# A change to a kernel

A Trainium2 kernel in raw Bass. Each change is traced through the code before it is run; then its result is given, and at the end why.

## The inputs

From the reference program:

~~~python
kernel_name = 'mk_gnn_resnorm_d1_gnn_r32_89f8e5'
_drawn_inputs = setup_inputs
def setup_inputs(seed: int=0):
    np.random.seed(seed)
    _w = jnp.asarray
    def _rec_inputs():
        import jax
        import jax.numpy as jnp
        _gk = jax.random.key(seed)
        x = -0.0002117 + 1 * jax.random.normal(jax.random.fold_in(_gk, 1), (10000, 512), jnp.float32)
        src = jax.random.randint(jax.random.fold_in(_gk, 2), (10000,), 0, 10000, jnp.int32)
        dst = jnp.minimum((10000 * jax.random.uniform(jax.random.fold_in(_gk, 3), (10000,)) ** 2.0).astype(jnp.int32), 9999)
        _o = jnp.argsort(dst, stable=True)
        src = src[_o]
        dst = dst[_o]
        return (x, src, dst)
    x, src, dst = _rec_inputs()
    def _L0_gnn_setup():
        import jax, jax.numpy as jnp
        import numpy as np
        from functools import partial
        N_NODES = 50000
        N_EDGES = 5000
        D = 512
        N_LAYERS = 8
        LN_EPS = 1e-05
        def _layer_norm(x, g, b):
            mu = jnp.mean(x, axis=-1, keepdims=True)
            var = jnp.mean(jnp.square(x - mu), axis=-1, keepdims=True)
            return (x - mu) * jax.lax.rsqrt(var + LN_EPS) * g + b
        key = jax.random.key(seed)
        ks = jax.random.split(key, 4)
        features = jax.random.normal(ks[0], (N_NODES, D), dtype=jnp.float32)
        src = jax.random.randint(ks[1], (N_EDGES,), 0, N_NODES, dtype=jnp.int64)
        dst = jax.random.randint(ks[2], (N_EDGES,), 0, N_NODES, dtype=jnp.int64)
        Ws = jax.random.normal(ks[3], (N_LAYERS, D, D), dtype=jnp.float32) * (1.0 / np.sqrt(D))
        bs = jnp.zeros((N_LAYERS, D), dtype=jnp.float32)
        ln_g = jnp.ones((N_LAYERS, D), dtype=jnp.float32)
        ln_b = jnp.zeros((N_LAYERS, D), dtype=jnp.float32)
        return {'features': features, 'src': src, 'dst': dst, 'Ws': Ws, 'bs': bs, 'ln_g': ln_g, 'ln_b': ln_b}
    _L0_gnn_all = _L0_gnn_setup()
    _L0_gnn_in = {k: v for k, v in _L0_gnn_all.items() if k in ('Ws', 'bs', 'ln_g', 'ln_b')}
    del _L0_gnn_all
    return {'x': x, 'src': src, 'dst': dst, 'L0_gnn_Ws': _L0_gnn_in['Ws'], 'L0_gnn_bs': _L0_gnn_in['bs'], 'L0_gnn_ln_g': _L0_gnn_in['ln_g'], 'L0_gnn_ln_b': _L0_gnn_in['ln_b']}
def setup_inputs(seed=0):
    import zlib
    import numpy as np
    out = dict(_drawn_inputs(seed))
    spreads = {'L0_gnn_bs': (0.0, 0.1), 'L0_gnn_ln_g': (1.0, 0.2), 'L0_gnn_ln_b': (0.0, 0.1)}
    factors = {}
    for name, (base, spread) in spreads.items():
        noise = np.random.default_rng([zlib.crc32(name.encode()), seed]).standard_normal(out[name].shape)
        drawn = base * np.exp(spread * noise) if base else spread * noise
        out[name] = jnp.asarray(drawn.astype(out[name].dtype))
    for name, factor in factors.items():
        out[name] = (out[name] * factor).astype(out[name].dtype)
    return out
~~~

## The kernel

This version passes the check below. Parts that the changes do not touch are left out, as marked.

~~~python
import concourse.bass as bass
from concourse import mybir
from contextlib import ExitStack
N = 10000
E = 10000
D = 512
LAYERS = 8
EPS = 1e-5
P = 128
KB = D // P
ET = P - 1
NE = 80
NR = 80
PADDED = NR * P
GS = 5
UN = 2 * GS
AHEAD = 3
FS = 8
# ... lines 19 to 21 left out
SETS = LEVELS + 2
NC = 2 * SETS
SLACK = 768
# ... lines 25 to 31 stand in the diff
CE = CT * P
CH = NE // CT
HT = 16
G = 4
# ... lines 36 to 40 left out
LC = LAYERS - 1
KINDS = 5
# ... lines 43 to 47 left out
def done(n):
    return n + PRIME
# ... lines 50 to 55 left out
def copy_no(a):
    return [q for q in range(LOOKUPS * CH) if not straight(q)][a]
def build(nc, x, src, dst, dst_prev, dst_row, Ws, bs, ln_g, ln_b, out):
# ... lines 59 to 65 stand in the diff
    ctx = ExitStack()
    with ctx:
        def sb(n, s, d=f32):
            return ctx.enter_context(nc.sbuf_tensor(n, s, d))
        def sem(n):
            return ctx.enter_context(nc.semaphore(n))
        agg_t = sb("agg_t", [P, KB, PADDED])
# ... lines 73 to 77 left out
        b_rows = sb("b_rows", [P, D], f32r)
        b_raw = w_raw
        with nc.sbuf_tensor("rows", [P, UN, D], f32) as gathered:
            rows = gathered
        s_hi = sb("s_hi", [P, 2, KB, P], f32r)
        s_lo = sb("s_lo", [P, 2, KB, P], f32r)
        sb("rows_rest", [P, UN - 5, D])
        co_vec_t = sb("constant_vectors", [P, D], f32r)
        made = [rows[:, 4, :], rows[:, 5, :]]
        gam, bet = rows[:, 6, :], rows[:, 7, :]
        with nc.sbuf_tensor("sel", [P, GS, P], f32) as selections:
            sel = selections
        sb("sel_first", [P, GS - TRIO, P])
        co_fac_t = sb("constant_factors", [P, TRIO, P], f32r)
        iota = sb("iota", [P, P])
        ones_w = sb("ones_w", [P, P], f32r)
        negm = sb("negm", [2, 1])
        idx = sb("idx", [P, 2, NT + UN], i32)
# ... lines 96 to 102 left out
        slot = sb("slot", [P, UN + 2], i32)
        quads_t = slot[0:1, UN:UN + 2]
# ... lines 105 to 110 left out
        ps_y = [ctx.enter_context(nc.psum_tensor(f"ps_y{i}", [P, D], f32)) for i in range(2)]
        ps_z = ctx.enter_context(nc.psum_tensor("ps_z", [P, D], f32))
        ps_l = [ps_g[:, 2 * i:2 * i + 2, :, :].rearrange("p a k n -> p (a k n)") for i in range(2)]
# ... lines 114 to 120 stand in the diff
        def view(flat, shape, d):
            if d is not f32:
                flat = flat.bitcast(d)
# ... lines 124 to 130 left out
        def words(shape, d):
            size = 1
            for n in shape[1:]:
                size *= n
            return size * (2 if d is bf16 else 4) // 4
# ... lines 136 to 143 left out
        rows_f = rows[:, :, :].rearrange("p a n -> p (a n)")
# ... lines 145 to 169 left out
        only, mixed, plain = part([NR, P]), part([NR, P]), part([NR, P])
# ... lines 171 to 174 left out
        before = part([NR, NC])
# ... lines 176 to 217 left out
        after, Space.at = Space.at, spot
# ... lines 219 to 225 left out
        after, Space.at = Space.at, spot
# ... lines 227 to 289 left out
        fh_ok = sem("row_factors_high_made")
        fl_ok = sem("row_factors_low_made")
        vh_ok = sem("row_vectors_high_made")
# ... lines 293 to 299 stand in the diff
        co_tick = sem("constant_ticks")
        hot_ok = sem("one_hots_made")
        hist_ok = sem("histograms_done")
# ... lines 303 to 333 left out
        tick = sem("pool_ticks")
        g_in = [sem(f"rows_gathered{k}") for k in range(UN)]
        sel_ok = sem("selection_made")
# ... lines 337 to 352 left out
        dve_tick = sem("dve_ticks")
# ... lines 354 to 360 left out
        pe_tick = sem("pe_ticks")
# ... lines 362 to 377 left out
        def within(value, low, high):
            return nc.s_assert_within(value, low, high,
                                      skip_runtime_bounds_check_because="ranks and counts of N nodes and E edges bound it")
        def layer_counts(eng, L, earlier=None):
# ... lines 382 to 391 stand in the diff
            return within(first + group * size, 0, NT - size)
        def column(eng, t, first_row):
            row = eng.value_load(q0[0:1, bass.ds(t, 1)], min_val=SLACK, max_val=ROWS)
# ... lines 395 to 400 stand in the diff
        TAIL = N - FULL * P
        QUADS = NR // GX
        TILES = [(t, P if t < FULL else TAIL) for t in range(FULL + 1)]
# ... lines 404 to 409 left out
        def _(sp):
# ... lines 411 to 414 left out
            for tile, table in ((p_b, bs), (p_g, ln_g), (p_z, ln_b)):
                sp.dma_start(tile, table[0:LC, :]).then_inc(prm_in, 16)
            for n in range(4):
                sp.dma_start(w_ring[n], Ws[1, n * P:(n + 1) * P, :]).then_inc(uw_in[n], 16)
# ... lines 419 to 429 stand in the diff
                             zero_row.unsqueeze(1).to_broadcast([P, ROWS // P, D])).then_inc(h_clear, 16)
            clear(hbufs[0])
# ... lines 432 to 436 left out
            for n in range(4, KB * LC):
# ... lines 438 to 441 left out
            sp.wait_ge(u_mm, KB * LC)
            for n in range(KB):
                sp.dma_start(w_ring[n], Ws[0, n * P:(n + 1) * P, :]).then_inc(w0_in, 16)
            clear(hbufs[1])
            sp.wait_ge(vh_ok, 1)
            for n in (0, 3):
                kinds = min(3, KINDS - n)
                sp.dma_start(vec_d[1:LAYERS, n:n + kinds, :], v_hi[:, 0:kinds, :].bitcast(f32)).then_inc(vec_st, 16)
            sp.wait_ge(vl_ok, 1)
            for n in (0, 3):
                kinds = min(3, KINDS - n)
                sp.dma_start(vec_d[1:LAYERS, KINDS + n:KINDS + n + kinds, :], v_lo[:, 0:kinds, :].bitcast(f32)).then_inc(vec_st, 16)
# ... lines 454 to 458 left out
            sp.dma_start(sums_d.unsqueeze(0), s_row).then_inc(sums_st, 16)
            sp.wait_ge(sums_st, 16)
# ... lines 461 to 467 stand in the diff
            sp.wait_ge(vec_st, 64)
            sp.wait_ge(h_clear, 32)
            sp.wait_ge(lay_ok, 1)
            sp.wait_ge(q0_ok, 1)
            rb = place(sp, 3, ROWS)
# ... lines 473 to 478 left out
            counts = layer_counts(sp, 0)
            for L in range(LAYERS):
                pairs, its, _, pb, ib, _ = counts
                base = pb * 2
                first_row = rb if L > 0 else qb
# ... lines 484 to 488 left out
                sp.wait_ge(agg_ok, done(ib * UN + its * UN))
# ... lines 490 to 492 left out
                if L + 1 < LAYERS:
                    counts = layer_counts(sp, L + 1, counts)
                if L + 1 < LAYERS:
                    for q in range(2):
                        weights(L + 1, q)
                    with sp.Fori(0, pairs) as pair:
# ... lines 499 to 508 left out
            def load(q):
                sp.dma_start(agg_t[:, :, bass.ds(q * D, D)],
                             x[bass.ds(q * D, D), :].rearrange("(k p) n -> p k n", p=P)).then_inc(x_in, 16)
# ... lines 512 to 519 left out
            sp.wait_ge(lo_ok, done(base + pairs * 2 + 2))
# ... lines 521 to 524 left out
            sp.dma_start(final_rows(FULL, TAIL), x[FULL * P:N, :]).then_inc(x_in, 16)
# ... lines 526 to 530 left out
        def _(pool):
# ... lines 532 to 588 left out
            def scaled(out, values, offset, size):
                link(g.tensor_scalar(out, values, offset, 1.0 / size, ALU.add, ALU.mult))
# ... lines 591 to 595 left out
            scaled(at_f[:, 0:1], ends[:, SETS - 2:SETS - 1], float(-(ET // 2)), ET)
            scaled(at_f[:, 1:2], co_edges, float(ET // 2), ET)
            whole(at_f[:, 0:2])
            link(g.memset(at_f[:, 2:3], 0.0))
            link(g.tensor_scalar(at_f[:, 3:4], co_all, float(SLACK + 1), None, ALU.add))
# ... lines 601 to 604 left out
            for n, (sums, all_co) in enumerate(((up_to, co_all), (ends, co_edges))):
                less(num_f[:, n, 1:4], sums[:, SETS:SETS + 1].to_broadcast([1, 3]), all_co.to_broadcast([1, 3]))
                less(num_f[:, n, 4:LAYERS], sums[:, SETS + 1:NC], all_co.to_broadcast([1, SETS - 1]))
# ... lines 608 to 611 left out
            link(g.tensor_scalar(rem_f[:, 0:1], at_f[:, 0:1], float(ET), None, ALU.mult))
            less(rem_f[:, 0:1], ends[:, SETS - 2:SETS - 1], rem_f[:, 0:1])
            link(g.tensor_tensor(rem_f[:, 1:2], num_f[:, 0, 1:2], num_f[:, 2, 1:2], ALU.add))
            link(g.tensor_tensor(rem_f[:, 0:1], rem_f[:, 0:1], rem_f[:, 1:2], ALU.add))
            link(g.tensor_scalar(num_f[:, 0, 0:1], rem_f[:, 0:1], 1.0, None, ALU.add))
            less(rem_f[:, 0:1], at_f[:, 1:2], at_f[:, 0:1])
# ... lines 618 to 627 stand in the diff
            link(g.tensor_scalar(pre_f[:, 0, :], pre_f[:, 0, :], 256.0, None, ALU.mult))
            link(g.tensor_tensor(pre_f[:, 0, :], pre_f[:, 0, :], num_f[:, 0, :], ALU.add))
            link(g.tensor_copy(lay_t[:, :], pre_f[:, 0, :]))
            link(g.tensor_scalar(num_f[:, 0, LAYERS - 1:LAYERS], num_f[:, 0, LAYERS - 1:LAYERS], float(PAIRS_MIN), None,
# ... lines 632 to 650 left out
            def turn(L, table, ib, group, landed=None):
                i = ib * UN + group * UN
                for k in range(UN):
                    if k % GS == 0:
                        pool.wait_ge(ix_ok, ib * 2 + group * 2 + (L * 2 + k // GS + 1))
                        pool.sem_inc(tick, 1)
                        pool.wait_ge(agg_ok, done(i + k - GS))
                        pool.sem_inc(tick, 1)
                    if 6 <= k < 6 + TRIO and L > 0:
                        pool.wait_ge(co_st[k - 6], landed * 16 + 16)
                        pool.sem_inc(tick, 1)
# ... lines 662 to 679 stand in the diff
                pool.wait_ge(hi_ok, done(j + 1))
                pool.sem_inc(tick, 1)
                g.tensor_tensor(s_lo[:, k, :, :], agg_t[:, :, bass.ds(c * P, P)], s_hi[:, k, :, :].bitcast(f32),
                                ALU.subtract).then_inc(lo_ok, 1)
            def inverse(j, k):
                pool.wait_ge(mv_ok, done(j + 1))
                pool.sem_inc(tick, 1)
# ... lines 687 to 689 left out
            def w_stage(pairs, pb):
                base, nb = pb * 2, pairs * 2
                low(base, 0, 0)
                low(base + 1, 1, 1)
                with pool.Fori(0, pairs - 1) as pair:
# ... lines 695 to 700 left out
            def stored(n):
                for k in range(2):
                    pool.wait_ge(h_st[k], 16 + n * 8)
# ... lines 704 to 711 stand in the diff
                    pool.wait_ge(agg_ok, done(ib * UN + its * UN))
# ... lines 713 to 720 stand in the diff
            pool.wait_ge(rank_in, 16)
            def gather(t, n):
                if t >= FS:
                    pool.wait_ge(f_sum, t - FS + 1)
                g.indirect_dma_start(out=rows[0:n, t % FS, :], out_offset=None, in_=hbufs[(LAYERS - 1) % 2][:, :],
                                     in_offset=bass.IndirectOffsetOnAxis(ap=idx_f[0:n, t:t + 1], axis=0))\
# ... lines 727 to 729 left out
            for q, (first, last) in enumerate(GROUPS):
                for t, n in TILES[first + FS:last + FS]:
                    gather(t, n)
                own = places(q)
                pool.wait_ge(f_ve, q + 1)
                g.tensor_tensor(f_rstd[:, own], f_var[:, own], mhalf[:, :].to_broadcast([P, own.stop - own.start]),
                                ALU.pow).then_inc(f_rs, 1)
        @block.vector
        def _(dve):
# ... lines 739 to 746 left out
            v.memset(ones_w[:, :].bitcast(f32), 1.0).then_inc(v_step, 1)
            v.memset(b_rows[:, :].bitcast(f32), 0.0).then_inc(v_step, 1)
# ... lines 749 to 766 left out
            for n, high, low in ((2, dst_hi, None), (0, src_hi, src_lo)):
                for c in range(NE // HT):
                    own, packs = slice(c * HT, c * HT + HT), slice(c * HT // G, (c + 1) * HT // G)
# ... lines 770 to 785 left out
            v.tensor_copy(b_rows[0:2, :], w_raw[0:2, 1, :]).then_inc(bh_ok, 1)
# ... lines 787 to 792 left out
            v.tensor_scalar(valid, node_i, float(N), None, ALU.is_lt).then_inc(v_step, 1)
# ... lines 794 to 814 left out
            def mask(q):
                n, c = divmod(q, CH)
                low = src_lo_t if n in BY_SRC else dst_lo_t
                own = slice(c * CE, c * CE + CE)
# ... lines 819 to 826 left out
                v.tensor_tensor(masked[:, q % 2, :], seen, low[:, own], ALU.mult).then_inc(mk_ok, 1)
            def take(q):
                n, c = divmod(q, CH)
                own = slice(c * CT, c * CT + CT)
# ... lines 831 to 843 left out
                v.tensor_copy(look[:, KEPT[n], own], ps_r[q % 2][:, 0:CT]).then_inc(fl_ev, 1)
# ... lines 845 to 881 left out
            def rank_step(c):
                if c == 0:
# ... lines 884 to 887 left out
                    v.tensor_tensor(cls[:, SETS + 1:NC, :], scans[:, 1:SETS, :],
                                    mixed.unsqueeze(1).to_broadcast([NR, SETS - 1, P]), ALU.mult).then_inc(v_step, 1)
# ... lines 890 to 1026 left out
            for c in range(CH):
# ... lines 1028 to 1030 left out
                own = slice(c * CT, c * CT + CT)
# ... lines 1032 to 1059 left out
            def indices(L, t, half):
                table = idx_h if L > 0 else idx_now
                v.tensor_copy(slot[:, half * GS:half * GS + GS], table[:, bass.ds(t, GS)]).then_inc(ix_ok, 1)
# ... lines 1063 to 1065 left out
            rb = place(dve, 3, ROWS)
# ... lines 1067 to 1077 left out
            v.tensor_copy(at_t[0:1, 2:3], q0[0:1, bass.ds(first_tile, 1)]).then_inc(q0_ok, 1)
# ... lines 1079 to 1084 left out
            with dve.Fori(0, groups) as group:
                t = group * GS
                for k in range(GS):
# ... lines 1088 to 1090 left out
                    dve.sem_inc(dve_tick, 1)
# ... lines 1092 to 1126 left out
            def zero_tail(at):
                v.tensor_copy(agg_t[:, :, bass.ds(at * P, 2 * P)],
                              zcol[:, :].unsqueeze(2).to_broadcast([P, KB, 2 * P])).then_inc(v_tail, 1)
            def sum_stage(L, its, pb, ib, nb, constants):
                base = pb * 2
                dve.wait_ge(lo_ok, done(base))
                dve.sem_inc(dve_tick, 1)
                zero_tail(nb - 2)
                v.memset(agg_t[:, :, 0:1], 0.0).then_inc(zero_ok, 1)
                if L == 0:
# ... lines 1137 to 1139 left out
                    v.tensor_copy(agg_t[:, :, bass.ds(within(rb - qb, 0, PADDED - 1), 1)], zcol[:, :].unsqueeze(2)).then_inc(zero_ok, 1)
                tile, first_row = (first_mixed, rb) if L > 0 else (first_tile, qb)
                def tiles():
                    with dve.Fori(0, its) as group:
                        t = tile_at(tile, group, UN)
                        i = ib * UN + group * UN
                        for k in range(UN):
# ... lines 1147 to 1149 left out
                            dve.sem_inc(dve_tick, 1)
                            dve.wait_ge(ev_ok, done(i + k + 1))
                            col = agg_t[:, :, bass.ds(r0, 1)]
                            v.tensor_tensor(col, ps_a[k % GS][:, :, 0:1], col, ALU.add).then_inc(edge_ok, 1)
                            if k % GS == GS - 1:
                                indices(L, t + k // GS * GS + UN, k // GS)
                def chunk(q):
                    if q == 0:
                        dve.wait_ge(y_ok, done(base))
                        dve.sem_inc(dve_tick, 1)
                    dve.wait_ge(raw_in[q % 2], (L * 2 + q // 2 - 1) * 16)
                    dve.sem_inc(dve_tick, 1)
# ... lines 1162 to 1165 left out
                def bias():
                    dve.wait_ge(b_in, (L + 1) * 16)
                    dve.sem_inc(dve_tick, 1)
                    v.tensor_copy(b_rows[0:2, :], b_raw[0:2, 0, :]).then_inc(bh_ok, 1)
                    dve.wait_ge(bh_ok, L + 1)
                    v.scalar_tensor_tensor(b_rows[0:2, :], b_rows[0:2, :].bitcast(f32), negm[:, :], b_raw[0:2, 0, :],
                                           ALU.mult, ALU.add).then_inc(b_ok, 1)
                if L > 0:
# ... lines 1174 to 1185 stand in the diff
                    dve.wait_ge(ix_ok, ib * 2 + its * 2 + (L * 2 + 2))
                    dve.wait_ge(sel_ok, ib * UN + its * UN + (L + 1) * AHEAD)
                    dve.sem_inc(dve_tick, 1)
                    first_tiles(L + 1)
            def centre(j, k):
# ... lines 1191 to 1193 left out
                dve.sem_inc(dve_tick, 1)
# ... lines 1195 to 1197 left out
                dve.sem_inc(dve_tick, 1)
                v.scalar_tensor_tensor(ps_t[k], ps_y[k][:, :], mv[:, k, 0:1], gam,
                                       ALU.subtract, ALU.mult).then_inc(t_ok, 1)
            def scale(j, k):
                dve.wait_ge(t_ok, done(j + 1))
                dve.sem_inc(dve_tick, 1)
# ... lines 1204 to 1206 left out
            def w_stage(L, pairs, pb):
                base, nb = pb * 2, pairs * 2
                dve.wait_ge(gb_in, (L + 1) * 32)
                dve.sem_inc(dve_tick, 1)
                centre(base, 0)
                with dve.Fori(0, pairs - 1) as pair:
# ... lines 1213 to 1218 left out
                scale(base + nb - 1, 1)
            first_tiles(0)
            counts = layer_counts(dve, 0)
# ... lines 1222 to 1229 stand in the diff
            def add(t, n):
                dve.wait_ge(hf_in[t % FS], 16 * (t // FS + 1))
                own = final_rows(t, n)
                v.tensor_tensor(own, own, rows[0:n, t % FS, :], ALU.add).then_inc(f_sum, 1)
# ... lines 1234 to 1239 left out
            def shift(q):
                own = places(q)
                dve.wait_ge(f_rs, q + 1)
                v.scalar_tensor_tensor(f_shift[:, own], f_mean[:, own, 0], -1.0, f_rstd[:, own],
# ... lines 1244 to 1246 left out
            for t, n in TILES:
# ... lines 1248 to 1252 left out
                for q, end in enumerate(ENDS[:-2]):
# ... lines 1254 to 1259 left out
        def _(act):
# ... lines 1261 to 1289 left out
            a.activation(c_cols.rearrange("p k (l n) -> p k l n", n=9)[:, :, :, 0],
                         ps_z[:, 0:KB * LC].rearrange("p (k l) -> p k l", l=LC), ACT.Copy).then_inc(cz_ok, 1)
            for q in range((LEVELS + 1) * CH, LOOKUPS * CH):
                if q == (LEVELS + 2) * CH:
                    act.wait_ge(u_mm, KB * LC)
                    act.wait_ge(lb_in, 48)
                    a.activation(l_u, ps_z[0:LC, :], ACT.Copy).then_inc(u_ev, 1)
# ... lines 1297 to 1312 left out
            with act.Fori(0, groups) as group:
                t = group * GS
                for k in range(GS):
                    r0 = column(act, t + k, SLACK)
# ... lines 1317 to 1320 left out
                    a.activation(s_row[0:1, bass.ds(r0 + 1, P - 1)], ps_a[k][0:1, 0, 1:P], ACT.Copy).then_inc(ss_ev, 1)
# ... lines 1322 to 1331 left out
            qb, rb = place(act, 2, ROWS), place(act, 3, ROWS)
            def constant_trio(L, n, g):
                row = trio_row(rb, g)
                def store(k):
                    hold(co_h, done(n * TRIO + k + 1))
                    act.dma_start(hbufs[L % 2][bass.ds(row + k * P, P), :], co_out[:, k, :]).then_inc(co_st[k], 16)
                for k in range(TRIO):
                    hold(co_pe, n * TRIO + k + 1)
                    hold(co_st[k], n * 16 + 16)
                    a.activation(co_out[:, k, :], ps_co[k], ACT.Gelu).then_inc(co_h, 1)
# ... lines 1342 to 1350 stand in the diff
                act.wait_ge(zero_ok, L + 2)
                tile, first_row = (first_mixed, rb) if L > 0 else (first_tile, qb)
                with act.Fori(0, its) as group:
                    t = tile_at(tile, group, UN)
                    for k in range(UN):
                        i = ib * UN + group * UN
                        r0 = column(act, t + k, first_row)
                        hold(agg_ok, done(i + k + 1))
                        hold(ev_ok, done(i + k))
                        a.activation(agg_t[:, :, bass.ds(r0 + 1, P - 1)], ps_a[k % GS][:, :, 1:P], ACT.Copy)\
                         .then_inc(ev_ok, 1)
            def high(j, c, k):
                hold(y_ok, done(j - 1))
                a.activation(s_hi[:, k, :, :], agg_t[:, :, bass.ds(c * P, P)], ACT.Copy).then_inc(hi_ok, 1)
            def gelu(j, j_pair, k, last, at):
# ... lines 1366 to 1368 left out
                if last:
                    hold(h_ok, done(j + 1))
                    act.dma_start(hbufs[(LAYERS - 1) % 2][at, :], made[k]).then_inc(h_st[k], 16)
            def w_stage(L, pairs, its, pb, ib):
                base, nb = pb * 2, pairs * 2
                hold(b_ok, done(L + 1))
                hold(y_ok, done(base - 1))
                hold(ev_ok, done(ib * UN + its * UN))
                hold(edge_ok, done(ib * UN + its * UN))
                for n in range(3):
                    high(base + n, n, n % 2)
                with act.Fori(0, pairs - 2) as pair:
                    c = pair * 2
                    for k in range(2):
                        j = base + c
                        high(j + k + 3, c + k + 3, 1 - k)
                        gelu(j + k, j, k, L + 1 == LAYERS, bass.ds(within(rb + (c + k) * P, 0, ROWS - P), P))
                high(base + nb - 1, nb - 1, 1)
                for n in range(4, 0, -1):
                    gelu(base + nb - n, base + nb - n - n % 2, n % 2, L + 1 == LAYERS,
# ... lines 1389 to 1397 stand in the diff
                w_stage(L, pairs, its, pb, ib)
            def add_eps(q):
                own = places(q)
                act.wait_ge(f_mv, GROUPS[q][1])
                a.activation(f_var[:, own], f_mean[:, own, 1], ACT.Copy, bias=EPS).then_inc(f_ve, 1)
            def result(q):
                act.wait_ge(f_sh, q + 1)
                for t, n in TILES[GROUPS[q][0]:GROUPS[q][1]]:
                    k, own = t % (2 * FS), final_rows(t, n)
                    a.activation(own, own, ACT.Identity, bias=f_shift[0:n, k:k + 1], scale=f_rstd[0:n, k:k + 1])\
# ... lines 1408 to 1414 left out
        def _(pe):
            mm = nc.tensor.matmul
# ... lines 1417 to 1423 left out
            def count(c, high, low_of, acc, ready):
                pe.wait_ge(hot_ok, ready + 2 * c + 2)
                for t in range(c * HT, c * HT + HT):
                    m = mm(acc[0:NR, 0:P], high[:, t // G, :, t % G], low_of(t), start=t == 0, stop=t == NE - 1)
# ... lines 1428 to 1495 left out
            def multiply(n):
# ... lines 1497 to 1500 left out
                mm(ps_z[0:LC, :], c_cols[:, n % KB, at:at + LC], w_ring[n % 4], start=n == 0,
                   stop=n == KB * LC - 1).then_inc(u_mm, 1)
# ... lines 1503 to 1532 left out
            def row_starts():
                pe.wait_ge(sums_ok, 1)
                mm(ps_y[1][0:NR, 0:NC], before_p[0:NR, 0:NR], row_sums, start=True, stop=False)
                mm(ps_y[1][0:NR, 0:NC], ones[0:NR, 0:NR], row_past, start=False, stop=True).then_inc(pre_ok, 1)
                mm(ps_y[1][0:NR, 16:16 + NC], ones[0:NR, 0:NR], row_sums, start=True, stop=True).then_inc(pre_ok, 1)
# ... lines 1538 to 1540 left out
            def places(n):
                marks = keep[:, n * SETS:n * SETS + SETS, :].rearrange("p a b -> p (a b)")
                mm(ps_y[1][:, 0:SETS * NE], before_b, marks, start=True, stop=True).then_inc(place_ok, 1)
                mm(ps_z[:, 0:SETS * NE], ones_b, marks, start=True, stop=True).then_inc(place_ok, 1)
# ... lines 1545 to 1555 left out
            for c in range(CH):
                k = c % 2
                for j in range(CT):
# ... lines 1559 to 1561 left out
                    mm(ps_f[0][:, 0:4 * NE].rearrange("p (a b) -> p a b", b=NE), put_lo[:, pack, :, j % G],
                       put_v[:, pack, 0:4, :, j % G], start=t == 0, stop=t == NE - 1)
                    m = mm(ps_f[1][:, 0:3 * NE].rearrange("p (a b) -> p a b", b=NE), put_lo[:, pack, :, j % G],
# ... lines 1565 to 1567 left out
            mm(ps_f[2][:, 0:NE], upto_b, new_b, start=True, stop=True)
            mm(ps_f[3][0:1, 0:NE], ones_b[:, 0:1], new_b, start=True, stop=True).then_inc(rel_ok, 1)
            pe.wait_ge(lay_ok, 1)
            groups = place(pe, 4, NE // GS)
            with pe.Fori(0, groups) as group:
                for k in range(GS):
                    t = group * GS
# ... lines 1575 to 1590 stand in the diff
                        i = ib * UN + group * UN
                        pe.wait_ge(sel_ok, i + (L * AHEAD + k + 1))
                        pe.sem_inc(pe_tick, 1)
                        pe.wait_ge(g_in[k], (ib + group + 1) * 16)
                        pe.sem_inc(pe_tick, 1)
                        for b in range(KB):
                            m = mm(ps_a[k % GS][:, b, :], rows[:, k, b * P:(b + 1) * P], sel[:, k % GS, :],
                                   start=True, stop=True)
                        m.then_inc(agg_ok, 1)
            def bridge(L, pb):
                pe.wait_ge(b_ok, done(L + 1))
                pe.sem_inc(pe_tick, 1)
                pe.wait_ge(t_ok, done(pb * 2 - 1))
                pe.sem_inc(pe_tick, 1)
                for _ in range(BRIDGE):
                    mm(ps_y[0][:, :], ones_w[:, :], b_rows[:, :], start=True, stop=True)
            def w_stage(L, pairs, pb):
                base = pb * 2
                pe.wait_ge(w_ok, done(L * KB + KB))
                pe.sem_inc(pe_tick, 1)
                pe.wait_ge(b_ok, done(L + 1))
                pe.sem_inc(pe_tick, 1)
                with pe.Fori(0, pairs) as pair:
                    c = pair * 2
                    for k in range(2):
                        j = base + c
                        pe.wait_ge(t_ok, done(j + k - 1))
                        pe.sem_inc(pe_tick, 1)
                        mm(ps_y[k][:, :], ones_w[:, :], b_rows[:, :], start=True, stop=False)
                        pe.wait_ge(hi_ok, done(j + k + 1))
                        pe.sem_inc(pe_tick, 1)
                        for b in range(KB):
                            mm(ps_y[k][:, :], s_hi[:, k, b, :], w_hi[:, b, :], start=False, stop=False)
                            mm(ps_y[k][:, :], s_hi[:, k, b, :], w_lo[:, b, :], start=False, stop=False)
                        pe.wait_ge(lo_ok, done(j + k + 1))
                        pe.sem_inc(pe_tick, 1)
                        for b in range(KB):
                            m = mm(ps_y[k][:, :], s_lo[:, k, b, :], w_hi[:, b, :], start=False, stop=b == KB - 1)
# ... lines 1629 to 1637 stand in the diff
                bridge(L, pb)
                w_stage(L, pairs, pb)
def kernel(x, src, dst, L0_gnn_Ws, L0_gnn_bs, L0_gnn_ln_g, L0_gnn_ln_b):
# ... lines 1641 to 1643 left out
    def tiles(e):
        flat = np.full(NE * ET, N, e.dtype)
        flat[:E] = e
        laid = np.full((P, NE), N, e.dtype)
        laid[:ET] = flat.reshape(NE, ET).T
        return laid
    arrays = {"in_x": np.ascontiguousarray(x), "in_src": tiles(np.asarray(src)), "in_dst": tiles(np.asarray(dst)),
              "in_dst_prev": tiles(np.roll(np.append(np.asarray(dst), np.asarray(dst).dtype.type(N)), 1)[:E]),
# ... lines 1652 to 1655 left out
    args = [nc.dram_tensor(k, v.shape, mybir.dt.from_np(v.dtype), kind="ExternalInput").ap()
            for k, v in arrays.items()]
    args.append(nc.dram_tensor("out_0", (N, D), f32, kind="ExternalOutput").ap())
    build(nc, *args)
    return run(nc, [arrays], core_ids=[0]).results[0]["out_0"]
~~~

## The check

Each version is built for the chip and then run in the instruction-level simulator with its race detector on. The run must end, and the outputs must be finite and agree with the reference within bounds. A version can fail by a data race, a semaphore race, a deadlock, NaN or inf, wrong values, a read of memory that it has not written, or a refusal by the build. The simulator fills memory that was never written with NaN and refuses most reads of bytes that still belong to an earlier tile.

## Change 1, to the kernel above

~~~diff
--- before.py
+++ after.py
@@ -25,7 +25,9 @@
 ROWS = PADDED + 1024
 NT = NE + UN
 TRIO = 3
-ITS_MIN, PAIRS_MIN, TRIOS_MIN = 1, 3, 2
+DUO = 2 * TRIO
+AHEAD_ROWS = DUO * P
+ITS_MIN, PAIRS_MIN, DUOS_MIN = 1, 3, 1
 BRIDGE = 9
 PRIME = 8
 CT = 8
@@ -59,7 +61,7 @@
     hbufs = [nc.dram_tensor(f"h_rows{i}", (ROWS, D), f32).ap() for i in range(2)]
     rank_d = nc.dram_tensor("node_rows", (P, NR), i32).ap()
     sums_d = nc.dram_tensor("constant_sums", (PADDED,), f32).ap()
-    coef_d = nc.dram_tensor("row_factors", (KINDS, LC, SLACK + PADDED), f32).ap()
+    coef_d = nc.dram_tensor("row_factors", (KINDS, LC, AHEAD_ROWS + SLACK + PADDED), f32).ap()
     vec_d = nc.dram_tensor("row_vectors", (LAYERS, 2 * KINDS, D), f32).ap()
     abc_d = nc.dram_tensor("variance_terms", (LC, 3), f32).ap()
     outs_d = nc.dram_tensor("out_degrees", (PADDED, COLS), f32).ap()
@@ -114,7 +116,9 @@
         ps_f = [ps_g[:, i, :, :].rearrange("p k n -> p (k n)") for i in range(GS)]
         ps_r = [ps_f[4][:, 0:CT], ps_y[0][:, 0:CT]]
         ps_co = [ps_y[0][:, :], ps_y[1][:, :], ps_f[3]]
-        co_out, co_vec, co_fac = rows[:, 6:9, :], co_vec_t[0:2 * KINDS, :], co_fac_t[0:2 * KINDS, :, :]
+        co_out = rows[:, 6:9, :]
+        co_vec = [co_vec_t[h * 32:h * 32 + 2 * KINDS, :] for h in range(2)]
+        co_fac = [co_fac_t[h * 32:h * 32 + 2 * KINDS, :, :] for h in range(2)]
         ps_t = [ps_z[:, :], ps_f[4]]
         class Space:
             at = 0
@@ -293,7 +297,7 @@
         vl_ok = sem("row_vectors_low_made")
         fac_st = sem("row_factors_stored")
         fill_st = sem("row_factors_filled")
-        co_in = sem("constant_factors_in")
+        co_in = [sem(f"constant_factors_in{h}") for h in range(2)]
         co_pe = sem("constant_products_done")
         co_h = sem("constant_gelu_done")
         co_st = [sem(f"constant_rows_stored{k}") for k in range(TRIO)]
@@ -382,10 +386,10 @@
             word = eng.value_load(lay_t[0:1, L:L + 1], min_val=0, max_val=(1 << 21) - 1)
             pairs = within(word & 255, 0, NR // 2 - PAIRS_MIN) + PAIRS_MIN
             its = within((word >> 8) & 255, 0, NE // UN - ITS_MIN) + ITS_MIN
-            trios = within(word >> 16, 0, N // (TRIO * P) + 1 - TRIOS_MIN) + TRIOS_MIN if L > 0 else 0
+            duos = within(word >> 16, 0, N // (DUO * P) + 1 - DUOS_MIN) + DUOS_MIN if L > 0 else 0
             if earlier is None:
-                return pairs, its, trios, 0, 0, 0
-            return (pairs, its, trios) + tuple(earlier[n] + earlier[n + 3] for n in range(3))
+                return pairs, its, duos, 0, 0, 0
+            return (pairs, its, duos) + tuple(earlier[n] + earlier[n + 3] for n in range(3))
         def place(eng, n, most):
             return eng.value_load(at_t[0:1, n:n + 1], min_val=SLACK if n in (2, 3) else 0, max_val=most)
         def tile_at(first, group, size):
@@ -395,6 +399,8 @@
             return within(row - first_row, 0, PADDED - P)
         def trio_row(rb, g):
             return within(rb - (g + 1) * (TRIO * P), 0, SLACK + PADDED - TRIO * P)
+        def factor_row(rb, g):
+            return within(rb - (g + 1) * (TRIO * P) + AHEAD_ROWS, 0, AHEAD_ROWS + SLACK + PADDED - TRIO * P)
         def both(factors):
             return factors.bitcast(f32r).unsqueeze(0).to_broadcast([2, KINDS, TRIO * P])
         FULL = N // P
@@ -419,11 +425,12 @@
             sp.wait_ge(rows_clear, 1)
             sp.wait_ge(v_step, 10)
             for n in range(2):
-                sp.dma_start(coef_d[n * 3:n * 3 + 2, :, 0:SLACK].rearrange("a l (b n) -> (a l) b n", b=2),
-                             b_rows[32:32 + 2 * LC, 0:SLACK // 2].bitcast(f32).unsqueeze(1).to_broadcast([2 * LC, 2, SLACK // 2]))\
+                sp.dma_start(coef_d[n * 3:n * 3 + 2, :, 0:AHEAD_ROWS + SLACK].rearrange("a l (b n) -> (a l) b n", b=4),
+                             b_rows[32:32 + 2 * LC, 0:SLACK // 2].bitcast(f32).unsqueeze(1).to_broadcast([2 * LC, 4, SLACK // 2]))\
                   .then_inc(fill_st, 16)
             sp.dma_start(coef_d[2, :, :].rearrange("l (p n) -> p l n", n=P),
-                         ones_w[0:(SLACK + PADDED) // P, :].bitcast(f32).unsqueeze(1).to_broadcast([(SLACK + PADDED) // P, LC, P]))\
+                         ones_w[0:(AHEAD_ROWS + SLACK + PADDED) // P, :].bitcast(f32).unsqueeze(1)
+                         .to_broadcast([(AHEAD_ROWS + SLACK + PADDED) // P, LC, P]))\
               .then_inc(fill_st, 16)
             def clear(h):
                 sp.dma_start(h.rearrange("(a p) n -> p a n", p=P),
@@ -461,7 +468,7 @@
             sp.dma_start(row_s, sums_d.rearrange("(p n) -> p n", n=NR)).then_inc(sums_in, 16)
             for n, made_ok, halves in ((0, fh_ok, fac_hi), (3, fl_ok, fac_lo)):
                 sp.wait_ge(made_ok, 2)
-                sp.dma_start(coef_d[n:n + 2, :, SLACK:].rearrange("k l (p n) -> p (k l) n", n=NR),
+                sp.dma_start(coef_d[n:n + 2, :, AHEAD_ROWS + SLACK:].rearrange("k l (p n) -> p (k l) n", n=NR),
                              halves.bitcast(f32).rearrange("p k l n -> p (k l) n")).then_inc(fac_st, 16)
             sp.wait_ge(fac_st, 32)
             sp.wait_ge(fill_st, 48)
@@ -618,10 +625,10 @@
             link(g.tensor_scalar(rem_f[:, 0:1], rem_f[:, 0:1], float(ET), None, ALU.mult))
             link(g.tensor_tensor(num_f[:, 1, 0:1], rem_f[:, 0:1], num_f[:, 1, 1:2], ALU.add))
             link(g.memset(num_f[:, 2, 0:1], 0.0))
-            for n, size, extra in ((0, 2 * P, 1), (1, UN * ET, 0), (2, TRIO * P, 0)):
+            for n, size, extra in ((0, 2 * P, 1), (1, UN * ET, 0), (2, DUO * P, 0)):
                 scaled(num_f[:, n, :], num_f[:, n, :], extra * size - (size - 1) / 2 + (1 - extra) * (size - 1), size)
             whole(num_f)
-            for n, least in enumerate((PAIRS_MIN, ITS_MIN, TRIOS_MIN)):
+            for n, least in enumerate((PAIRS_MIN, ITS_MIN, DUOS_MIN)):
                 link(g.tensor_scalar(num_f[:, n, :], num_f[:, n, :], float(least), float(-least), ALU.max, ALU.add))
             link(g.tensor_scalar(pre_f[:, 0, :], num_f[:, 2, :], 256.0, None, ALU.mult))
             link(g.tensor_tensor(pre_f[:, 0, :], pre_f[:, 0, :], num_f[:, 1, :], ALU.add))
@@ -662,18 +669,19 @@
                     g.indirect_dma_start(out=rows[:, k, :], out_offset=None, in_=table[:, :],
                                          in_offset=bass.IndirectOffsetOnAxis(ap=slot[:, k:k + 1], axis=0))\
                      .then_inc(g_in[k], 16)
-            def load_factors(L, n):
-                own = coef_d[:, L - 1, bass.ds(trio_row(rb, n), TRIO * P)]
-                g.dma_start(co_fac.rearrange("r a n -> r (a n)"), both(own)).then_inc(co_in, 16)
+            def load_factors(L, n, h):
+                own = coef_d[:, L - 1, bass.ds(factor_row(rb, n * 2 + h), TRIO * P)]
+                g.dma_start(co_fac[h].rearrange("r a n -> r (a n)"), both(own)).then_inc(co_in[h], 16)
             def sum_stage(L, table, its, ib, pb, constants):
                 landed = None
                 if L > 0:
-                    with pool.Fori(1, constants[0]) as n:
-                        pool.wait_ge(co_pe, (constants[1] + n) * TRIO)
-                        pool.sem_inc(tick, 1)
-                        load_factors(L, n)
+                    with pool.Fori(0, constants[0]) as n:
+                        for h in range(2):
+                            pool.wait_ge(co_pe, (constants[1] + n) * DUO + (h + 1) * TRIO)
+                            pool.sem_inc(tick, 1)
+                            load_factors(L, n + 1, h)
                     stored(pb * 2)
-                    landed = constants[0] + constants[1]
+                    landed = (constants[0] + constants[1]) * 2
                 with pool.Fori(0, its) as group:
                     turn(L, table, ib, group, landed)
             def low(j, c, k):
@@ -704,8 +712,8 @@
                     pool.sem_inc(tick, 1)
             counts, rb = layer_counts(pool, 0), place(pool, 3, ROWS)
             for L in range(LAYERS):
-                pairs, its, trios, pb, ib, cb = counts
-                sum_stage(L, hbufs[(L - 1) % 2] if L > 0 else x, its, ib, pb, (trios, cb))
+                pairs, its, duos, pb, ib, cb = counts
+                sum_stage(L, hbufs[(L - 1) % 2] if L > 0 else x, its, ib, pb, (duos, cb))
                 if L + 1 < LAYERS:
                     counts = layer_counts(pool, L + 1, counts)
                 if L + 1 < LAYERS:
@@ -713,8 +721,9 @@
                     pool.sem_inc(tick, 1)
                     pool.wait_ge(sel_ok, ib * UN + its * UN + (L + 1) * AHEAD)
                     pool.sem_inc(tick, 1)
-                    g.dma_start(co_vec, vec_d[L + 1, :, :].bitcast(f32r)).then_inc(co_in, 16)
-                    load_factors(L + 1, 0)
+                    for h in range(2):
+                        g.dma_start(co_vec[h], vec_d[L + 1, :, :].bitcast(f32r)).then_inc(co_in[h], 16)
+                        load_factors(L + 1, 0, h)
                 w_stage(pairs, pb)
             g.engine_nop().then_inc(lo_ok, 2)
             stored(pb * 2 + pairs * 2)
@@ -1174,12 +1183,13 @@
                     for q in range(KB):
                         chunk(q)
                     bias()
-                    trios, cb = constants
-                    dve.wait_ge(co_pe, (cb + trios) * TRIO)
-                    dve.sem_inc(dve_tick, 1)
+                    duos, cb = constants
+                    for h in range(2):
+                        dve.wait_ge(co_in[h], (cb + duos) * 16 + L * 32)
+                        dve.sem_inc(dve_tick, 1)
                 select(tile + AHEAD - 1, AHEAD - 1).then_inc(sel_ok, 1)
                 if L > 0:
-                    dve.wait_ge(co_h, done((cb + trios) * TRIO))
+                    dve.wait_ge(co_h, done((cb + duos) * DUO))
                     dve.sem_inc(dve_tick, 1)
                 tiles()
                 if L + 1 < LAYERS:
@@ -1222,8 +1232,8 @@
             dve.wait_ge(fac_st, 32)
             link(v.memset(agg_t[:, :, 1:4 * P], 0.0))
             for L in range(LAYERS):
-                pairs, its, trios, pb, ib, cb = counts
-                sum_stage(L, its, pb, ib, pairs * 2, (trios, cb))
+                pairs, its, duos, pb, ib, cb = counts
+                sum_stage(L, its, pb, ib, pairs * 2, (duos, cb))
                 if L + 1 < LAYERS:
                     counts = layer_counts(dve, L + 1, counts)
                 w_stage(L, pairs, pb)
@@ -1342,9 +1352,10 @@
                     if k > 0:
                         store(k - 1)
                 store(TRIO - 1)
-            def constant_stage(L, trios, cb):
-                with act.Fori(0, trios) as g:
-                    constant_trio(L, cb + g, g)
+            def constant_stage(L, duos, cb):
+                with act.Fori(0, duos) as g:
+                    for h in range(2):
+                        constant_trio(L, (cb + g) * 2 + h, g * 2 + h)
             def sum_stage(L, its, pb, ib):
                 hold(lo_ok, done(pb * 2))
                 act.wait_ge(v_tail, L + 2)
@@ -1389,9 +1400,9 @@
                          bass.ds(within(rb + (nb - n) * P, 0, ROWS - P), P))
             counts = layer_counts(act, 0)
             for L in range(LAYERS):
-                pairs, its, trios, pb, ib, cb = counts
+                pairs, its, duos, pb, ib, cb = counts
                 if L > 0:
-                    constant_stage(L, trios, cb)
+                    constant_stage(L, duos, cb)
                 sum_stage(L, its, pb, ib)
                 if L + 1 < LAYERS:
                     counts = layer_counts(act, L + 1, counts)
@@ -1575,16 +1586,18 @@
                     pe.wait_ge(ss_sel, t + k + 1)
                     pe.sem_inc(pe_tick, 1)
                     mm(ps_a[k][0:1, 0, :], ones[:, 0:1], sel[:, k, :], start=True, stop=True).then_inc(ss_mm, 1)
-            def constant_stage(L, pb, trios, cb):
+            def constant_stage(L, pb, duos, cb):
                 pe.wait_ge(t_ok, done(pb * 2))
                 pe.sem_inc(pe_tick, 1)
-                with pe.Fori(0, trios) as g:
-                    pe.wait_ge(co_in, (cb + g) * 16 + (L + 1) * 16)
-                    pe.sem_inc(pe_tick, 1)
-                    for k in range(TRIO):
-                        pe.wait_ge(co_h, done((cb + g) * TRIO - TRIO + k + 1))
+                with pe.Fori(0, duos) as g:
+                    for h in range(2):
+                        n = (cb + g) * DUO + h * TRIO
+                        pe.wait_ge(co_in[h], (cb + g) * 16 + L * 32)
                         pe.sem_inc(pe_tick, 1)
-                        mm(ps_co[k], co_fac[:, k, :], co_vec, start=True, stop=True).then_inc(co_pe, 1)
+                        for k in range(TRIO):
+                            pe.wait_ge(co_h, done(n - TRIO + k + 1))
+                            pe.sem_inc(pe_tick, 1)
+                            mm(ps_co[k], co_fac[h][:, k, :], co_vec[h], start=True, stop=True).then_inc(co_pe, 1)
             def sum_stage(L, its, ib):
                 with pe.Fori(0, its) as group:
                     for k in range(UN):
@@ -1629,9 +1642,9 @@
                         m.then_inc(y_ok, 1)
             counts = layer_counts(pe, 0)
             for L in range(LAYERS):
-                pairs, its, trios, pb, ib, cb = counts
+                pairs, its, duos, pb, ib, cb = counts
                 if L > 0:
-                    constant_stage(L, pb, trios, cb)
+                    constant_stage(L, pb, duos, cb)
                 sum_stage(L, its, ib)
                 if L + 1 < LAYERS:
                     counts = layer_counts(pe, L + 1, counts)
~~~

### Trace

1. The diff in order.
- Constants: `DUO = 6`, `AHEAD_ROWS = 768`, `DUOS_MIN = 1` instead of `TRIOS_MIN = 2`.
- `coef_d` grows by 768 columns at its front.
- `co_vec` and `co_fac` become two copies each, at partitions 0..9 and 32..41.
- `co_in` becomes two semaphores.
- `layer_counts` returns duos; `factor_row` is new.
- Both `coef_d` fills and the real factor store move to the new layout.
- The rounding size and the minimum of the packed count change.
- Pool: `load_factors(L, n, h)`, a loop from 0, `landed` doubled, and preloads for both halves.
- DVE: the `co_pe` wait is replaced by two `co_in` waits, and the `co_h` total changes.
- ACT and PE: constant stages run two trios per trip.

2. DRAM layout. The last dimension is 768 + 768 + 10240 = 11776 = 92 * 128. The ones fill uses 92 partitions of `ones_w`, which has 128. The zero fill covers 0:1536 as 4 blocks of 384, and `SLACK // 2` is 384; its source has 14 partitions for 2 * 7 rows. The real factors go to 1536: with 128 * 80 = 10240 elements. Kinds 0, 1, 3 and 4 are covered by fill plus store, and kind 2 by ones. Every column is written, and `fac_st` 32 and `fill_st` 48 still count two and three DMAs.

3. Do factor columns still match node rows? Column used to equal row with data from 768; data now starts at 1536 and `factor_row` adds 768. They match, while `trio_row` for the stores keeps the old numbering.

4. Rounding. The offset for size 768 is -383.5 + 767 = 383.5. A count of 0 gives 0.499, rounding to 0; 1 gives 0.5007, to 1; 768 gives 1.4993, to 1; 769 gives 1.5007, to 2. That is a ceiling. The largest, 10000, gives 14; the bound is 10000 // 768 + 1 - 1 = 13 plus 1 = 14. The packed field holds 13 at most, so the word stays below 2^21.

5. Can an index go below zero? The last computed trio is 2 * duos - 1, at row `rb - duos * 768`. The prefetch reaches `n + 1 = duos`, h = 1, at `rb - (2 * duos + 2) * 384 + 768`, the same number. `at_f[:, 3:4]` makes rb equal to co_all + 769. For a count c of at most co_all, duos * 768 is at most c + 767, so the result is at least 2. With c = 0, one duo gives rb - 768, at least 1. The lines that form the constant counts are left out; the printed names support c not above co_all. The upper ends, near 11153 against 11392 and 10385 against 10624, also fit.

6. Do the extra stored rows damage anything? Rounding to 768 stores up to 767 rows below the needed range. Rows between SLACK and rb hold constant nodes with their own factors, so they get proper values. Rows under SLACK get the filled factors, which are finite. The old code could also store below SLACK when it rounded, though no deeper than 383 rows for a large count. A reader of rows 2..384 would sit in a left-out line; none is printed.

7. Counts on `co_in[h]`. A layer adds 32 in the preload (vector and factors) and 16 per trip. At L = 1, cb = 0, PE waits 32, 48, and so on. Suppose layer 1 has 13 duos: it ends at 32 + 208 = 240, the preload makes it 272, and PE at L = 2, g = 0 waits 13 * 16 + 64 = 272. The DVE wait at L = 1 is 13 * 16 + 32 = 240, the full total.

8. Can two DMAs on one semaphore fake a completion? The Trainium skill's DMA page warns that early engine increments of a later DMA can fill an earlier count. The preload pair is waited on by its sum, so both must have landed. A load for trip n + 1 goes out after `co_pe >= (cb + n) * 6 + (h + 1) * 3`, and PE issued those products after waiting for the previous load. The layer's last load precedes DVE's `co_in` waits, then `select(...).then_inc(sel_ok, 1)`, then Pool's `sel_ok` wait before the next preload. The threshold therefore stays unambiguous, and the two writers of `co_fac[h]` are ordered.

9. DVE lost its `co_pe` wait, and `select(tile + AHEAD - 1, AHEAD - 1)` writes selection slot 2, under `co_fac_t`. Are PE's reads finished? The last h = 1 load was issued after `co_pe >= (cb + duos - 1) * 6 + 6`, all products. DVE waits until that load lands, which covers both the reads and the unused prefetch write. The h = 0 load has its own wait. This replacement carries the old guarantee.

10. `co_vec_t` follows four row widths of `s_hi` and `s_lo` and five of `rows_rest`, so it lies under row 9. Pool's last loop wait holds until all products are done, ahead of any gather into row 9. The next write to both halves follows the wait on `sel_ok`, beside a preceding wait whose line is left out but unchanged.

11. PE. Stationary and moving operands both start at partition 32 for h = 1, a legal row group with K = 10. The PSUM page says writes from different row tiles to one bank collide. Trio h = 1 with k writes the bank of h = 0 with k. Its wait is `done(n - TRIO + k + 1)` with n = 3, so `done(k + 1)`: ACT has already evacuated the earlier product k. Different k use different banks: `ps_y[0]`, `ps_y[1]`, `ps_f[3]`. At L = 1 the first wait is done(-2) = 6, under PRIME 8. The stage opens on `t_ok`, so earlier full-height products into `ps_y` are consumed.

12. ACT. Trio numbers are `(cb + g) * 2 + h`, consecutive: 0, 1, 2, 3. `co_pe` waits of n * 3 + k + 1 match PE's increments; `co_st[k]` gets 16 per trio, so `landed = (duos + cb) * 2` is the right total. DVE's `done((cb + duos) * DUO)` equals all gelus. Each trio index keeps its rows and its k in every layer, so rewrites of a row are chained by `co_st[k]`.

13. Deadlock? Pool's loads wait for PE, PE waits for earlier loads and ACT, and ACT waits for PE and its own stores. The loop loads need no selection from DVE. Both halves are preloaded, so trip 0 starts, and trip 1 needs loads whose conditions trip 0 fulfils. DVE's final wait needs nothing later from DVE.

14. Forecast. No fault is certain or found. The riskiest access is DVE's select over `co_fac_t` after the removed wait, closed by `dve.wait_ge(co_in[h], (cb + duos) * 16 + L * 32)` together with Pool's `co_pe` wait before each load. What remains open is the left-out count arithmetic and any reader of low slack rows. The version is expected to pass.

Verdict before the run: it passes the check (chance of passing: 84 in 100).

### Result

The version passed the check. It also gave the right result on a Trainium2 chip.

## Why change 1 passed

A near version failed with a data race:

~~~text
RaceCondition: Single-core race (core 0)
WRITE(sel) without proper synchronization with prior op WRITE(constant_factors) that updates constant_factors_in0 to 48, but this WRITE only waited on constant_factors_in0 >= 32. The prior op is SDMA packets on SWDGE queue 0 (qPoolDynamic) engines 4,5 (#114 on engine 0).
[cut]
~~~

From that version to this one (the hunks that bear on the fault; 3 others are left out):

~~~diff
--- before.py
+++ after.py
@@ -27,4 +27,5 @@
 TRIO = 3
 DUO = 2 * TRIO
+AHEAD_ROWS = DUO * P
 ITS_MIN, PAIRS_MIN, DUOS_MIN = 1, 3, 1
 BRIDGE = 9
@@ -399,4 +400,6 @@
         def trio_row(rb, g):
             return within(rb - (g + 1) * (TRIO * P), 0, SLACK + PADDED - TRIO * P)
+        def factor_row(rb, g):
+            return within(rb - (g + 1) * (TRIO * P) + AHEAD_ROWS, 0, AHEAD_ROWS + SLACK + PADDED - TRIO * P)
         def both(factors):
             return factors.bitcast(f32r).unsqueeze(0).to_broadcast([2, KINDS, TRIO * P])
@@ -667,10 +671,10 @@
                      .then_inc(g_in[k], 16)
             def load_factors(L, n, h):
-                own = coef_d[:, L - 1, bass.ds(trio_row(rb, n * 2 + h), TRIO * P)]
+                own = coef_d[:, L - 1, bass.ds(factor_row(rb, n * 2 + h), TRIO * P)]
                 g.dma_start(co_fac[h].rearrange("r a n -> r (a n)"), both(own)).then_inc(co_in[h], 16)
             def sum_stage(L, table, its, ib, pb, constants):
                 landed = None
                 if L > 0:
-                    with pool.Fori(0, constants[0] - 1) as n:
+                    with pool.Fori(0, constants[0]) as n:
                         for h in range(2):
                             pool.wait_ge(co_pe, (constants[1] + n) * DUO + (h + 1) * TRIO)
@@ -1181,6 +1185,7 @@
                     bias()
                     duos, cb = constants
-                    dve.wait_ge(co_pe, (cb + duos) * DUO)
-                    dve.sem_inc(dve_tick, 1)
+                    for h in range(2):
+                        dve.wait_ge(co_in[h], (cb + duos) * 16 + L * 32)
+                        dve.sem_inc(dve_tick, 1)
                 select(tile + AHEAD - 1, AHEAD - 1).then_inc(sel_ok, 1)
                 if L > 0:
@@ -1588,5 +1593,5 @@
                     for h in range(2):
                         n = (cb + g) * DUO + h * TRIO
-                        pe.wait_ge(co_in[h], (cb + g) * 16 + (L + 1) * 16)
+                        pe.wait_ge(co_in[h], (cb + g) * 16 + L * 32)
                         pe.sem_inc(pe_tick, 1)
                         for k in range(TRIO):
~~~

The place most likely to break is DVE's `select(tile + AHEAD - 1, AHEAD - 1)`, which writes `sel` slot 2 over `co_fac`. The near version guarded it only with `dve.wait_ge(co_pe, (cb + duos) * DUO)`, and so covered only loads that PE had waited for.

Its Pool loop was `pool.Fori(0, constants[0] - 1)`, and `DUOS_MIN` is 1. With `duos` = 1 at `L` = 1, the preload brings `co_in[0]` to 32 and PE waits for 32. The message names a `constant_factors` write reaching 48. That can only be a loop load, since a vector preload writes `constant_vectors` and the next factor preload would reach at least 64. With `duos` of 2 or more, PE would have waited for 48. So likely a loop with no trips still ran its body once; the message does not give the trip count.

The new version runs `pool.Fori(0, constants[0])`, at least one trip, and `dve.wait_ge(co_in[h], (cb + duos) * 16 + L * 32)` waits for every load, including the one no product uses. For `duos` = 1 that is 48. PE's offset becomes `L * 32`, because a layer now adds 32 + 16 * `duos`. `factor_row` adds 768 so that the surplus load stays inside `coef_d`. The deciding rule, from the message and the code: DVE's overwrite of a buffer that Pool's DMAs fill needs a wait that covers the last DMA's completion, also when no product uses that load.

The trace in hindsight. Step 9 decided it: it saw that the `co_in` waits cover "the unused prefetch write", and steps 7 and 8 give the counts.

Step 10 is false where it says "a preceding wait whose line is left out": `pool.wait_ge(agg_ok, done(ib * UN + its * UN))` is printed, directly before the part given by the diff.

The other numbers recount correctly: 11776 columns, 14 duos at most, 240 and 272, and lowest starts of 2 for a positive count and 1 for a count of 0.

Step 5 rested on left-out count arithmetic, and step 6 on possible unseen readers of low rows; the pass settles both for the tested input only. The trace did not ask what a loop with no trips would do, which the chosen bound avoids.

To carry over. When prefetch loads are regrouped and the minimum count drops, check that each loop still has at least one trip, and that a later overwrite of the buffer waits for the completion of every load, unused ones included, and not only for the products that consumed some of them.
